# A change to a kernel

A Trainium2 kernel in raw Bass. Each change is traced through the code before it is run; then its result is given, and at the end why.

## The inputs

From the reference program:

~~~python
kernel_name = 'mk_cond_resid_d4_seqx_r8_8ac655'
~~~

The reference program's inputs, by name, type and shape:

~~~text
x: float32 [8, 128, 512]
condB_coeff: float32 [8]
itok_B_0_2: int32 [8]
itok_B_14_62: int32 [8]
itok_B_3_7: int32 [8]
mask_Bx4096x4096_ik1: int32 [8, 512, 512]
L0_cond_W: float32 [512, 512]
L0_cond_b: float32 [512]
L1_cond_W: float32 [512, 512]
L1_cond_lora_A: float32 [5, 512, 32]
L1_cond_lora_B_w: float32 [512, 32]
L2_cond_W: float32 [512, 512]
L2_cond_b: float32 [512]
L2_cond_lora_A: float32 [64, 512, 16]
L2_cond_lora_B: float32 [64, 512, 16]
L3_cond_A: float32 [8, 512, 16]
L3_cond_B: float32 [8, 16, 512]
~~~

## The kernel

This version passes the check below.

~~~python
from contextlib import ExitStack
import concourse.bass as bass
from concourse import mybir
P = 128
F32 = mybir.dt.float32
F32R = mybir.dt.float32r
I32 = mybir.dt.int32
ALU = mybir.AluOpType
ACT = mybir.ActivationFunctionType
def lora_stack_kernel(nc, x, coeff, idx1, idx2, idx3, mask, w0, b0, w1, a1, b1, w2, b2, a2, bm2, a3, bm3, consts, out):
    B, S, D = x.shape
    C = D // P
    NPAIR = B // 2
    R1 = a1.shape[2]
    R2 = a2.shape[2]
    R3 = bm3.shape[1]
    Q = 4
    SCALE1, SCALE2 = 0.5, 2.0
    W2B = 2 * S
    assert S == P and R1 * Q == P and 2 * R2 * Q == P and 2 * R3 * Q == P
    groups = [("x", 0), ("x", 1)] + [("w0", c) for c in range(C)]
    groups += [("w1", 0), ("w1", 1), ("x1", 0), ("w1", 2), ("w1", 3), ("b1", 0), ("x1", 1)]
    FIRST = len(groups)
    for p in range(NPAIR):
        more = p + 1 < NPAIR
        fill1 = [[("x", 2 * p + 2)] * more, [("b2", p)], [("a3", p)], [("b3", p)]]
        fill2 = [[("x1", 2 * p + 2)] * more, [("x", 2 * p + 3)] * more, [], []]
        for o in range(C):
            groups += fill1[o] + [("w2", o)] * (p == 0)
        for o in range(C):
            groups += fill2[o]
        groups += [("x1", 2 * p + 3)] * more
    number = {g: n for n, g in enumerate(groups)}
    slot = [n % (4 if n < FIRST else 2) for n in range(len(groups))]
    last_user = [max([m for m in range(n) if slot[m] == slot[n]], default=None) for n in range(len(groups))]
    split_number = {g: n for n, g in enumerate([g for g in groups if g[0] != "w0"])}
    low_number = {(layer, p): 3 * p + layer - 1 for p in range(NPAIR) for layer in (1, 2, 3)}
    raws = [("w", 0), ("m", 0), ("m", 1), ("w", 1), ("w", 2)] + [("m", b) for b in range(2, B)]
    RAW = 4
    raw_number = {g: n for n, g in enumerate(raws)}
    with ExitStack() as ctx:
        def sb(name, shape, dt=F32):
            return ctx.enter_context(nc.sbuf_tensor(name, shape, dt))
        def ps(name, shape):
            return ctx.enter_context(nc.psum_tensor(name, shape, F32))
        def sem(name):
            return ctx.enter_context(nc.semaphore(name))
        ident = sb("ident", [P, P])[:, :]
        pairmask = sb("pairmask", [P, W2B])[:, :]
        ident_r = sb("ident_r", [P, P], F32R)
        idx_sb = sb("idx_sb", [1, 3 * B], I32)
        coeff_sb = sb("coeff_sb", [P, B])
        coeff2 = sb("coeff2", [P, B])
        ncoeff = sb("ncoeff", [P, B])
        xsum = sb("xsum", [P, B])
        b0_sb = sb("b0_sb", [P, D])
        b2_sb = sb("b2_sb", [P, C])
        junk = sb("junk", [P, D], mybir.dt.bfloat16)
        raw = [sb(f"raw{i}", [P, C, D]) for i in range(RAW)]
        x_in = [sb(f"x_in{i}", [P, 2, D]) for i in range(2)]
        a1_in = sb("a1_in", [P, C, 4, R1])
        a2_in = sb("a2_in", [P, C, 4, R2])
        bm2_in = sb("bm2_in", [P, C, 4, R2])
        a3_in = sb("a3_in", [P, C, 4, R3])
        bm3_in = sb("bm3_in", [2 * R3, 2, D])
        b1_in = sb("b1_in", [P, C, R1])
        turn_b = sb("turn_b", [P, C, Q, 2 * R2])
        turn_a = sb("turn_a", [P, C, Q, 2 * R3])
        w0t = sb("w0t", [P, C, D])
        w1t = [sb(f"w1t_{s}", [P, C, D], F32R) for s in ("hi", "lo")]
        w2t = [sb(f"w2t_{s}", [P, C, D], F32R) for s in ("hi", "lo")]
        e_hi_sb = [sb(f"e_hi{i}", [P, C, D], F32R) for i in range(2)]
        e_sum_sb = [sb(f"e_sum{i}", [P, C, D]) for i in range(2)]
        e_lo_sb = [sb(f"e_lo{i}", [P, C, D], F32R) for i in range(2)]
        xt = [[sb(f"xt{i}_{s}", [P, C, S], F32R) for s in ("hi", "lo")] for i in range(2)]
        x1_sb = [sb(f"x1_{i}", [P, D]) for i in range(2)]
        x1t = [sb(f"x1t_{s}", [P, C, W2B], F32R) for s in ("hi", "lo")]
        x2t = [sb(f"x2t_{s}", [P, C, W2B], F32R) for s in ("hi", "lo")]
        x3t = [sb(f"x3t_{s}", [P, C, W2B], F32R) for s in ("hi", "lo")]
        a1_st = sb("a1_st", [P, C, 2, Q, R1], F32R)
        a2_st = sb("a2_st", [P, C, Q, 2 * R2], F32R)
        b3_st = sb("b3_st", [P, C, Q, 2 * R3], F32R)
        b1_st = sb("b1_st", [P, D], F32R)
        b2_st = sb("b2_st", [P, D], F32R)
        a3_st = sb("a3_st", [P, D], F32R)
        low_sb = sb("low_sb", [P, W2B], F32R)
        out_sb = [sb(f"out_sb{i}", [P, D]) for i in range(2)]
        ps_a = [ps(f"ps_a{i}", [P, D]) for i in range(2)]
        ps_lt = [ps(f"ps_l{i}", [P, C, P]) for i in range(2)]
        ps_t = [ps(f"ps_t{i}", [P, C, P]) for i in range(2)] + ps_lt
        ps_l = [t[:, :, :].rearrange("p c q -> p (c q)")[:, 0:W2B] for t in ps_lt]
        ps_low = ps("ps_low", [P, D])
        ps_o = ps("ps_o", [P, D])
        ident_in = sem("ident_in")
        pairmask_in = sem("pairmask_in")
        coeff_in = sem("coeff_in")
        bias_in = sem("bias_in")
        idx_in = sem("idx_in")
        raw_in = [[sem(f"raw{i}_in{h}") for h in range(2)] for i in range(RAW)]
        x_arrived = [sem(f"x_arrived{i}") for i in range(2)]
        b1_arrived = sem("b1_arrived")
        picked = [sem(f"picked{p}") for p in range(NPAIR)]
        diag_added = [sem(f"diag{k}_added") for k in range(3)]
        ident_ready = sem("ident_ready")
        coeff_ready = sem("coeff_ready")
        staged = sem("staged")
        a1_hi = sem("a1_hi")
        a2_hi = sem("a2_hi")
        a1_done = sem("a1_done")
        a2_done = sem("a2_done")
        xsum_done = sem("xsum_done")
        tr_ready = sem("tr_ready")
        tr_hi = sem("tr_hi")
        tr_done = sem("tr_done")
        e_sum = sem("e_sum")
        e_hi = sem("e_hi")
        e_lo = [sem("e_lo_dve"), sem("e_lo_pool")]
        a_ready = sem("a_ready")
        x1_done = sem("x1_done")
        low_ready = sem("low_ready")
        low_hi = sem("low_hi")
        low_done = sem("low_done")
        l_ready = sem("l_ready")
        l_hi = sem("l_hi")
        l_done = sem("l_done")
        o_ready = sem("o_ready")
        o_done = sem("o_done")
        out_sent = [sem(f"out_sent{i}") for i in range(2)]
        block = ctx.enter_context(nc.Block())
        @block.sync
        def _(sp):
            def load_raw(kind, n):
                i = raw_number[kind, n]
                if i >= RAW:
                    was, m = raws[i - RAW]
                    if was == "m":
                        sp.wait_ge(e_sum, 2 * m + 2)
                    else:
                        sp.wait_ge(tr_ready, number[f"w{m}", C - 1] + 1)
                if kind == "w":
                    src, dst = (w0, w1, w2)[n], raw[i % RAW][:, :, :]
                else:
                    src, dst = mask[n], raw[i % RAW][:, :, :].bitcast(I32)
                for h in range(2):
                    part = slice(2 * h, 2 * h + 2)
                    sp.dma_start(dst[:, part, :], src.rearrange("(c p) n -> p c n", p=P)[:, part, :])\
                      .then_inc(raw_in[i % RAW][h], 16)
            def load_x(p):
                if p >= 2:
                    sp.wait_ge(tr_ready, number["x", 2 * p - 3] + 1)
                    sp.wait_ge(xsum_done, 2 * p - 2)
                sp.dma_start(x_in[p % 2][:, :, :],
                             x[2 * p:2 * p + 2].rearrange("b s d -> s b d")).then_inc(x_arrived[p % 2], 16)
            def pick(p):
                if p >= 2:
                    sp.wait_ge(tr_ready, number["b3", p - 2] + 1)
                    sp.wait_ge(staged, 2 * p - 1)
                    sp.wait_ge(a1_done, 2 * p - 2)
                    sp.wait_ge(a2_done, p - 1)
                for b in (2 * p, 2 * p + 1):
                    def index(k, n):
                        return sp.value_load(idx_sb[0:1, k * B + b:k * B + b + 1], min_val=0, max_val=n - 1)
                    i1 = index(0, a1.shape[0])
                    sp.dma_start(a1_in[:, :, b % 4, :],
                                 a1[bass.ds(i1, 1)].rearrange("l (c p) r -> p (l c) r", p=P)).then_inc(picked[p], 16)
                    i2 = index(1, a2.shape[0])
                    sp.dma_start(a2_in[:, :, b % 4, :],
                                 a2[bass.ds(i2, 1)].rearrange("l (c p) r -> p (l c) r", p=P)).then_inc(picked[p], 16)
                    sp.dma_start(bm2_in[:, :, b % 4, :],
                                 bm2[bass.ds(i2, 1)].rearrange("l (p c) r -> p (l c) r", p=P)).then_inc(picked[p], 16)
                    i3 = index(2, a3.shape[0])
                    sp.dma_start(a3_in[:, :, b % 4, :],
                                 a3[bass.ds(i3, 1)].rearrange("l (p c) r -> p (l c) r", p=P)).then_inc(picked[p], 16)
                    sp.dma_start(bm3_in[R3 * (b % 2):R3 * (b % 2) + R3, p % 2, :],
                                 bm3[bass.ds(i3, 1)].rearrange("l r i -> (l r) i")).then_inc(picked[p], 16)
            sp.dma_start(ident, consts[:, 0:P]).then_inc(ident_in, 16)
            load_x(0)
            load_raw("w", 0)
            load_raw("m", 0)
            for k, src in enumerate((idx1, idx2, idx3)):
                sp.dma_start(idx_sb[0:1, k * B:(k + 1) * B], src.rearrange("(a n) -> a n", a=1)).then_inc(idx_in, 16)
            load_raw("m", 1)
            load_raw("w", 1)
            sp.dma_start(b1_in[:, :, :], b1.rearrange("(p c) r -> p c r", p=P)).then_inc(b1_arrived, 16)
            sp.wait_ge(idx_in, 48)
            pick(0)
            load_raw("w", 2)
            load_x(1)
            load_raw("m", 2)
            pick(1)
            load_raw("m", 3)
            for p in range(NPAIR):
                if p + 2 < NPAIR:
                    load_x(p + 2)
                    load_raw("m", 2 * p + 4)
                    pick(p + 2)
                    load_raw("m", 2 * p + 5)
                for b in (2 * p, 2 * p + 1):
                    sp.wait_ge(o_done, b + 1)
                    sp.dma_start(out[b], out_sb[b % 2][:, :]).then_inc(out_sent[b % 2], 16)
            for i in range(2):
                sp.wait_ge(out_sent[i], 16 * NPAIR)
        @block.gpsimd
        def _(pool):
            def diagonal(k):
                i = raw_number["w", k]
                for c in range(C):
                    if c % 2 == 0:
                        pool.wait_ge(raw_in[i % RAW][c // 2], 16 * (i // RAW + 1))
                    d = raw[i % RAW][:, c, c * P:(c + 1) * P]
                    nc.gpsimd.tensor_tensor(d, d, ident, ALU.add).then_inc(diag_added[k], 1)
            def e_rest(b):
                pool.wait_ge(e_hi, 2 * b + 2)
                part = slice(C // 2, C)
                nc.gpsimd.tensor_tensor(e_lo_sb[b % 2][:, part, :], e_sum_sb[b % 2][:, part, :],
                                        e_hi_sb[b % 2][:, part, :].bitcast(F32), ALU.subtract).then_inc(e_lo[1], 1)
            def a1_rest(p):
                for b in range(2):
                    pool.wait_ge(a1_hi, 2 * p + b + 1)
                    nc.gpsimd.tensor_tensor(a1_st[:, :, b, Q - 1, :], a1_in[:, :, p % 2 * 2 + b, :],
                                            a1_st[:, :, b, 0, :].bitcast(F32), ALU.subtract).then_inc(a1_done, 1)
            def a2_rest(p):
                pool.wait_ge(a2_hi, p + 1)
                src = a2_in[:, :, p % 2 * 2:p % 2 * 2 + 2, :].rearrange("p c b r -> p c (b r)")
                nc.gpsimd.tensor_tensor(a2_st[:, :, Q - 1, :], src, a2_st[:, :, 0, :].bitcast(F32),
                                        ALU.subtract).then_inc(a2_done, 1)
            pool.dma_start(coeff_sb[:, :], coeff.partition_broadcast(P)).then_inc(coeff_in, 16)
            pool.wait_ge(raw_in[raw_number["m", 0]][1], 16)
            pool.dma_start(pairmask, consts[:, P:P + W2B]).then_inc(pairmask_in, 16)
            pool.dma_start(b0_sb[:, :], b0.partition_broadcast(P)).then_inc(bias_in, 16)
            pool.dma_start(b2_sb[:, :], b2.rearrange("(c p) -> p c", p=P),
                           allow_slow_non_contiguous=True).then_inc(bias_in, 16)
            pool.wait_ge(ident_in, 16)
            e_rest(0)
            e_rest(1)
            a1_rest(0)
            diagonal(2)
            a2_rest(0)
            e_rest(2)
            for p in range(NPAIR - 1):
                e_rest(2 * p + 3)
                a1_rest(p + 1)
                if 2 * p + 4 < B:
                    e_rest(2 * p + 4)
                a2_rest(p + 1)
        @block.tensor
        def _(pe):
            def group(g, blocks):
                n = number[g]
                was = last_user[n]
                if was is not None:
                    if groups[was][0] == "w0":
                        pe.wait_ge(tr_hi, was + 1)
                    else:
                        pe.wait_ge(tr_done, split_number[groups[was]] + 1)
                for m, cols, src in blocks:
                    last = pe.transpose(ps_t[slot[n]][0:m, cols[0], 0:cols[1]], src, ident[0:cols[1], 0:cols[1]])
                last.then_inc(tr_ready, 1)
            def x_turn(b):
                pe.wait_ge(x_arrived[b // 2 % 2], 16 * (b // 4 + 1))
                group(("x", b), [(P, (c, P), x_in[b // 2 % 2][:, b % 2, c * P:(c + 1) * P]) for c in range(C)])
            def w_turn(k, c):
                r = raw[raw_number["w", k] % RAW]
                if c == 0:
                    for h in range(2):
                        pe.wait_ge(raw_in[raw_number["w", k] % RAW][h], 16 * (raw_number["w", k] // RAW + 1))
                pe.wait_ge(diag_added[k], c + 1)
                group((f"w{k}", c), [(P, (o, P), r[:, o, c * P:(c + 1) * P]) for o in range(C)])
            def x1_turn(b):
                pe.wait_ge(x1_done, b + 1)
                group(("x1", b), [(P, (c, P), x1_sb[b % 2][:, c * P:(c + 1) * P]) for c in range(C)])
            def columns_turn(name, p, src):
                pe.wait_ge(staged, {"b1": 1, "b2": 2 * p + 2, "a3": 2 * p + 3}[name])
                group((name, p), [(P, (c, P), src[:, c, :, :]) for c in range(C)])
            def b3_turn(p):
                pe.wait_ge(picked[p], 16 * 10)
                group(("b3", p), [(P, (c, 2 * R3), bm3_in[:, p % 2, c * P:(c + 1) * P]) for c in range(C)])
            def natural(b, fill=None):
                pe.wait_ge(tr_done, split_number["x", b] + 1)
                if b >= 2:
                    pe.wait_ge(x1_done, b - 1)
                if b % 2 == 0 and b >= 4:
                    pe.wait_ge(o_done, b - 2)
                xh, xl = xt[b % 2]
                eh, el = e_hi_sb[b % 2], e_lo_sb[b % 2]
                for c in range(C):
                    if c % 2 == 0:
                        pe.wait_ge(e_hi, 2 * b + c // 2 + 1)
                    pe.matmul(ps_a[b % 2][:, :], xh[:, c, :], eh[:, c, :], start=(c == 0), stop=False)
                    pe.matmul(ps_a[b % 2][:, :], xl[:, c, :], eh[:, c, :], start=False, stop=False)
                if fill:
                    fill()
                for c in range(C):
                    if c % 2 == 0:
                        pe.wait_ge(e_lo[c // 2], b + 1)
                    last = pe.matmul(ps_a[b % 2][:, :], xh[:, c, :], el[:, c, :], start=False, stop=(c == C - 1))
                last.then_inc(a_ready, 1)
            def low(layer, p, src, stack):
                n = low_number[layer, p]
                if n:
                    pe.wait_ge(low_done, n)
                if layer == 1:
                    for b in range(2):
                        if b == 1:
                            pe.wait_ge(tr_done, split_number["x1", 2 * p + 1] + 1)
                        for c in range(C):
                            for s in range(2):
                                last = pe.matmul(ps_low[:, b * S:(b + 1) * S], stack[:, c, b, :, :],
                                                 src[s][:, c, b * S:b * S + S],
                                                 start=(c == 0 and s == 0), stop=(c == C - 1 and s == 1))
                else:
                    for c in range(C):
                        pe.wait_ge(l_done, 8 * p + 4 * (layer - 2) + c + 1)
                        for s in range(2):
                            last = pe.matmul(ps_low[:, 0:W2B], stack[:, c, :, :], src[s][:, c, :],
                                             start=(c == 0 and s == 0), stop=(c == C - 1 and s == 1))
                last.then_inc(low_ready, 1)
            def turned(layer, p, src, w, second, fill):
                f = 2 * p + layer - 1
                for o in range(C):
                    if 4 * f + o >= 2:
                        pe.wait_ge(l_done, 4 * f + o - 1)
                    cols = slice(o * P, (o + 1) * P)
                    for c in range(C):
                        pe.matmul(ps_l[o % 2], w[0][:, c, cols], src[0][:, c, :], start=(c == 0), stop=False)
                        pe.matmul(ps_l[o % 2], w[0][:, c, cols], src[1][:, c, :], start=False, stop=False)
                        pe.matmul(ps_l[o % 2], w[1][:, c, cols], src[0][:, c, :], start=False, stop=False)
                    if o == 0:
                        pe.wait_ge(low_done, low_number[layer, p] + 1)
                    pe.matmul(ps_l[o % 2], second[:, cols], low_sb[:, :], start=False, stop=True)\
                        .then_inc(l_ready, 1)
                    fill(o)
            def layer1(p):
                def fill(o):
                    if o == 0 and p + 1 < NPAIR:
                        x_turn(2 * p + 2)
                    if o == 1:
                        columns_turn("b2", p, turn_b)
                    if o == 2:
                        columns_turn("a3", p, turn_a)
                    if o == 3:
                        b3_turn(p)
                    if p == 0:
                        w_turn(2, o)
                pe.wait_ge(tr_done, split_number["x1", 2 * p] + 1)
                pe.wait_ge(a1_done, 2 * p + 2)
                low(1, p, x1t, a1_st)
                turned(1, p, x1t, w1t, b1_st, fill)
            def layer2(p):
                def fill(o):
                    if o == 0 and p + 1 < NPAIR:
                        x1_turn(2 * p + 2)
                    if o == 1 and p + 1 < NPAIR:
                        x_turn(2 * p + 3)
                pe.wait_ge(tr_done, split_number["b3", p] + 1)
                if p == 0:
                    pe.wait_ge(tr_done, split_number["w2", C - 1] + 1)
                pe.wait_ge(a2_done, p + 1)
                low(2, p, x2t, a2_st)
                turned(2, p, x2t, w2t, b2_st, fill)
            def layer3(p):
                low(3, p, x3t, b3_st)
                banks = (ps_o, ps_a[0])
                if p:
                    pe.wait_ge(o_done, 2 * p)
                pe.wait_ge(x1_done, min(2 * p + 3, B))
                for b in range(2):
                    for c in range(C):
                        for s in range(2):
                            pe.matmul(banks[b][:, c * P:(c + 1) * P], x3t[s][:, c, b * S:(b + 1) * S], ident_r[:, :],
                                      start=(c == 0 and s == 0), stop=False, skip_group_check=True)
                if p + 1 < NPAIR:
                    x1_turn(2 * p + 3)
                pe.wait_ge(low_done, low_number[3, p] + 1)
                for b in range(2):
                    pe.matmul(banks[b][:, :], low_sb[:, b * S:(b + 1) * S], a3_st[:, :], start=False, stop=True,
                              skip_group_check=True).then_inc(o_ready, 1)
            pe.wait_ge(ident_in, 16)
            x_turn(0)
            x_turn(1)
            for c in range(C):
                w_turn(0, c)
            natural(0)
            def fill():
                w_turn(1, 0)
                w_turn(1, 1)
                x1_turn(0)
                w_turn(1, 2)
            natural(1, fill)
            w_turn(1, 3)
            columns_turn("b1", 0, turn_b)
            x1_turn(1)
            pe.wait_ge(ident_ready, 1)
            for p in range(NPAIR):
                layer1(p)
                if p + 1 < NPAIR:
                    natural(2 * p + 2)
                layer2(p)
                if p + 1 < NPAIR:
                    natural(2 * p + 3)
                layer3(p)
        @block.scalar
        def _(act):
            def round_group(g, dst, view=None, scale=1.0):
                act.wait_ge(tr_ready, number[g] + 1)
                src = ps_t[slot[number[g]]][:, :, :] if view is None else view(ps_t[slot[number[g]]])
                act.activation(dst, src, ACT.Copy, scale=scale).then_inc(tr_hi, 1)
            def x_sum(b):
                act.wait_ge(x_arrived[b // 2 % 2], 16 * (b // 4 + 1))
                act.wait_ge(coeff_ready, 2)
                if b:
                    act.wait_ge(xsum_done, b)
                act.activation(junk[:, :], x_in[b // 2 % 2][:, b % 2, :], ACT.Copy, scale=ncoeff[:, b:b + 1],
                               accum_out=xsum[:, b:b + 1]).then_inc(xsum_done, 1)
            def x_round(b):
                if b >= 2:
                    act.wait_ge(a_ready, b - 1)
                round_group(("x", b), xt[b % 2][0][:, :, :])
            def e_round(b, h):
                act.wait_ge(e_sum, 2 * b + h + 1)
                if b >= 2:
                    act.wait_ge(a_ready, b - 1)
                part = slice(2 * h, 2 * h + 2)
                act.activation(e_hi_sb[b % 2][:, part, :], e_sum_sb[b % 2][:, part, :], ACT.Copy).then_inc(e_hi, 1)
            def x1_round(b):
                round_group(("x1", b), x1t[0][:, :, (b % 2) * S:(b % 2 + 1) * S])
            def natural_order(t):
                return t[:, :, :].rearrange("k c q -> k q c")
            def b2_round(p):
                round_group(("b2", p), b2_st[:, :].rearrange("k (q c) -> k q c", c=C), natural_order, SCALE2)
            def a3_round(p):
                round_group(("a3", p), a3_st[:, :].rearrange("k (q c) -> k q c", c=C), natural_order)
            def b3_round(p):
                round_group(("b3", p), b3_st[:, :, 0:Q - 1, :],
                            lambda t: t[:, :, 0:2 * R3].unsqueeze(2).broadcast_to([P, C, Q - 1, 2 * R3]))
            def block_round(layer, p, o):
                act.wait_ge(l_ready, 8 * p + 4 * (layer - 1) + o + 1)
                if layer == 1:
                    act.activation(x2t[0][:, o, :], ps_l[o % 2], ACT.Copy).then_inc(l_hi, 1)
                else:
                    act.activation(x3t[0][:, o, :], ps_l[o % 2], ACT.Identity, bias=b2_sb[:, o:o + 1])\
                       .then_inc(l_hi, 1)
            def outs(p):
                for b in range(2):
                    act.wait_ge(o_ready, 2 * p + b + 1)
                    if p:
                        act.wait_ge(out_sent[b], 16 * p)
                    act.activation(out_sb[b][:, :], (ps_o, ps_a[0])[b][:, :], ACT.Copy).then_inc(o_done, 1)
            def stage(dst, src, last_group):
                if last_group:
                    act.wait_ge(tr_ready, number[last_group] + 1)
                act.activation(dst[:, :, :, :], src.unsqueeze(2).broadcast_to([P, C, Q, 2 * R2]), ACT.Copy)\
                   .then_inc(staged, 1)
            def pair_of(t, p):
                return t[:, :, p % 2 * 2:p % 2 * 2 + 2, :].rearrange("p c b r -> p c (b r)")
            def adapters_stage(p):
                act.wait_ge(picked[p], 16 * 10)
                stage(turn_b, pair_of(bm2_in, p), ("b2", p - 1) if p else ("b1", 0))
                stage(turn_a, pair_of(a3_in, p), ("a3", p - 1) if p else None)
            def a1_stack(p):
                act.wait_ge(picked[p], 16 * 10)
                if p:
                    act.wait_ge(low_ready, low_number[1, p - 1] + 1)
                for b in range(2):
                    act.activation(a1_st[:, :, b, 0:Q - 1, :],
                                   a1_in[:, :, p % 2 * 2 + b, :].unsqueeze(2).broadcast_to([P, C, Q - 1, R1]),
                                   ACT.Copy).then_inc(a1_hi, 1)
            def a2_stack(p):
                act.wait_ge(picked[p], 16 * 10)
                if p:
                    act.wait_ge(low_ready, low_number[2, p - 1] + 1)
                act.activation(a2_st[:, :, 0:Q - 1, :],
                               pair_of(a2_in, p).unsqueeze(2).broadcast_to([P, C, Q - 1, 2 * R2]),
                               ACT.Copy).then_inc(a2_hi, 1)
            act.wait_ge(ident_in, 16)
            act.activation(ident_r[:, :], ident, ACT.Copy).then_inc(ident_ready, 1)
            def w_round(k, w, c):
                round_group((f"w{k}", c), w[:, c, :].rearrange("p (o q) -> p o q", o=C))
            x_round(0)
            x_round(1)
            for c in range(C):
                w_round(0, w0t, c)
            for b in range(2):
                for h in range(2):
                    e_round(b, h)
                x_sum(b)
            act.wait_ge(b1_arrived, 16)
            stage(turn_b, b1_in[:, :, :], None)
            w_round(1, w1t[0], 0)
            w_round(1, w1t[0], 1)
            x1_round(0)
            w_round(1, w1t[0], 2)
            a1_stack(0)
            w_round(1, w1t[0], 3)
            round_group(("b1", 0), b1_st[:, :].rearrange("k (q c) -> k q c", c=C), natural_order, SCALE1)
            x1_round(1)
            adapters_stage(0)
            a2_stack(0)
            act.wait_ge(bias_in, 32)
            for p in range(NPAIR):
                more = p + 1 < NPAIR
                block_round(1, p, 0)
                if more:
                    x_round(2 * p + 2)
                if p == 0:
                    w_round(2, w2t[0], 0)
                block_round(1, p, 1)
                b2_round(p)
                if p == 0:
                    w_round(2, w2t[0], 1)
                    e_round(2, 0)
                elif more:
                    e_round(2 * p + 3, 0)
                block_round(1, p, 2)
                a3_round(p)
                if p == 0:
                    w_round(2, w2t[0], 2)
                    e_round(2, 1)
                block_round(1, p, 3)
                b3_round(p)
                if p == 0:
                    w_round(2, w2t[0], 3)
                elif more:
                    e_round(2 * p + 3, 1)
                if more:
                    x_sum(2 * p + 2)
                if p == 0:
                    e_round(3, 0)
                if more:
                    adapters_stage(p + 1)
                    a1_stack(p + 1)
                block_round(2, p, 0)
                if more:
                    x1_round(2 * p + 2)
                if p == 0:
                    e_round(3, 1)
                block_round(2, p, 1)
                if more:
                    x_round(2 * p + 3)
                if 0 < p and 2 * p + 4 < B:
                    e_round(2 * p + 4, 0)
                block_round(2, p, 2)
                block_round(2, p, 3)
                if p == 0:
                    e_round(4, 0)
                elif 2 * p + 4 < B:
                    e_round(2 * p + 4, 1)
                if more:
                    x_sum(2 * p + 3)
                    a2_stack(p + 1)
                    x1_round(2 * p + 3)
                outs(p)
                if p == 0:
                    e_round(4, 1)
        @block.vector
        def _(dve):
            def rest_group(g, dst, hi, view=None, scale=1.0):
                dve.wait_ge(tr_hi, number[g] + 1)
                src = ps_t[slot[number[g]]][:, :, :] if view is None else view(ps_t[slot[number[g]]])
                if scale == 1.0:
                    op = dve.tensor_tensor(dst, src, hi.bitcast(F32), ALU.subtract)
                else:
                    op = dve.scalar_tensor_tensor(dst, src, scale, hi.bitcast(F32), ALU.mult, ALU.subtract)
                op.then_inc(tr_done, 1)
            def x_rest(b):
                rest_group(("x", b), xt[b % 2][1][:, :, :], xt[b % 2][0][:, :, :])
            def e_build(b, h):
                i = raw_number["m", b]
                dve.wait_ge(raw_in[i % RAW][h], 16 * (i // RAW + 1))
                part = slice(2 * h, 2 * h + 2)
                if b >= 2:
                    dve.wait_ge(e_lo[h], b - 1)
                dve.scalar_tensor_tensor(e_sum_sb[b % 2][:, part, :], raw[i % RAW][:, part, :].bitcast(I32),
                                         coeff2[:, b:b + 1], w0t[:, part, :], ALU.mult, ALU.add).then_inc(e_sum, 1)
            def e_rest(b):
                dve.wait_ge(e_hi, 2 * b + 1)
                part = slice(0, C // 2)
                dve.tensor_tensor(e_lo_sb[b % 2][:, part, :], e_sum_sb[b % 2][:, part, :],
                                  e_hi_sb[b % 2][:, part, :].bitcast(F32), ALU.subtract).then_inc(e_lo[0], 1)
            def x1_take(b):
                dve.wait_ge(a_ready, b + 1)
                dve.wait_ge(xsum_done, b + 1)
                if b >= 2:
                    dve.wait_ge(tr_ready, number["x1", b - 2] + 1)
                dve.scalar_tensor_tensor(x1_sb[b % 2][:, :], ps_a[b % 2][:, :], xsum[:, b:b + 1], b0_sb[:, :],
                                         ALU.add, ALU.add).then_inc(x1_done, 1)
            def x1_rest(b):
                cols = slice((b % 2) * S, (b % 2 + 1) * S)
                rest_group(("x1", b), x1t[1][:, :, cols], x1t[0][:, :, cols])
            def natural_order(rows):
                return lambda t: t[rows, :, :].rearrange("k c q -> k q c")
            def third_rows(t, g, scale):
                rows = slice(2 * R1, 3 * R1)
                part = t[rows, :].rearrange("k (q c) -> k q c", c=C)
                rest_group(g, part, part, natural_order(rows), scale)
            def b3_rest(p):
                rest_group(("b3", p), b3_st[:, :, Q - 1, :], b3_st[:, :, 0, :], lambda t: t[:, :, 0:2 * R3])
            def low_take(layer, p):
                n = low_number[layer, p]
                dve.wait_ge(low_ready, n + 1)
                rows = slice(R1, 2 * R1)
                if layer == 1:
                    dve.tensor_copy(low_sb[:, :], ps_low[:, 0:W2B]).then_inc(low_hi, 1)
                    dve.wait_ge(low_hi, n + 1)
                    dve.tensor_tensor(low_sb[rows, :], ps_low[rows, 0:W2B], low_sb[rows, :].bitcast(F32),
                                      ALU.subtract).then_inc(low_done, 1)
                    return
                if n == 1:
                    dve.wait_ge(pairmask_in, 16)
                dve.tensor_tensor(low_sb[:, :], ps_low[:, 0:W2B], pairmask, ALU.mult).then_inc(low_hi, 1)
                dve.wait_ge(low_hi, n + 1)
                for b in range(2):
                    cols = slice(b * S, (b + 1) * S)
                    last = dve.scalar_tensor_tensor(low_sb[rows, cols], ps_low[rows, cols],
                                                    pairmask[rows, b * S:b * S + 1], low_sb[rows, cols].bitcast(F32),
                                                    ALU.mult, ALU.subtract)
                last.then_inc(low_done, 1)
            def block_rest(layer, p, o):
                dve.wait_ge(l_hi, 8 * p + 4 * (layer - 1) + o + 1)
                if layer == 1:
                    dve.tensor_tensor(x2t[1][:, o, :], ps_l[o % 2], x2t[0][:, o, :].bitcast(F32),
                                      ALU.subtract).then_inc(l_done, 1)
                else:
                    dve.scalar_tensor_tensor(x3t[1][:, o, :], ps_l[o % 2], b2_sb[:, o:o + 1],
                                             x3t[0][:, o, :].bitcast(F32), ALU.add, ALU.subtract).then_inc(l_done, 1)
            def w_rest(k, w, c):
                rest_group((f"w{k}", c), w[1][:, c, :].rearrange("p (o q) -> p o q", o=C),
                           w[0][:, c, :].rearrange("p (o q) -> p o q", o=C))
            def diagonal(k):
                i = raw_number["w", k]
                for c in range(C):
                    if c % 2 == 0:
                        dve.wait_ge(raw_in[i % RAW][c // 2], 16 * (i // RAW + 1))
                    d = raw[i % RAW][:, c, c * P:(c + 1) * P]
                    dve.tensor_tensor(d, d, ident, ALU.add).then_inc(diag_added[k], 1)
            dve.wait_ge(coeff_in, 16)
            dve.tensor_scalar(ncoeff[:, :], coeff_sb[:, :], -1.0, None, ALU.mult).then_inc(coeff_ready, 1)
            dve.tensor_scalar(coeff2[:, :], coeff_sb[:, :], 2.0, None, ALU.mult).then_inc(coeff_ready, 1)
            dve.wait_ge(coeff_ready, 2)
            dve.wait_ge(ident_in, 16)
            x_rest(0)
            diagonal(0)
            x_rest(1)
            for b in range(2):
                for h in range(2):
                    if b == 0:
                        dve.wait_ge(tr_hi, number["w0", 2 * h + 1] + 1)
                    e_build(b, h)
                e_rest(b)
            diagonal(1)
            dve.wait_ge(bias_in, 32)
            x1_take(0)
            w_rest(1, w1t, 0)
            w_rest(1, w1t, 1)
            x1_rest(0)
            x1_take(1)
            w_rest(1, w1t, 2)
            w_rest(1, w1t, 3)
            third_rows(b1_st, ("b1", 0), SCALE1)
            x1_rest(1)
            for p in range(NPAIR):
                more = p + 1 < NPAIR
                low_take(1, p)
                block_rest(1, p, 0)
                if more:
                    x_rest(2 * p + 2)
                if p == 0:
                    w_rest(2, w2t, 0)
                    e_build(2, 0)
                elif more:
                    e_build(2 * p + 3, 0)
                block_rest(1, p, 1)
                third_rows(b2_st, ("b2", p), SCALE2)
                if p == 0:
                    w_rest(2, w2t, 1)
                    e_build(2, 1)
                block_rest(1, p, 2)
                third_rows(a3_st, ("a3", p), 1.0)
                if p == 0:
                    w_rest(2, w2t, 2)
                    e_rest(2)
                elif more:
                    e_build(2 * p + 3, 1)
                block_rest(1, p, 3)
                b3_rest(p)
                if p == 0:
                    w_rest(2, w2t, 3)
                    e_build(3, 0)
                elif more:
                    e_rest(2 * p + 3)
                if more:
                    x1_take(2 * p + 2)
                low_take(2, p)
                if p == 0:
                    e_build(3, 1)
                block_rest(2, p, 0)
                if more:
                    x1_rest(2 * p + 2)
                if 0 < p and 2 * p + 4 < B:
                    e_build(2 * p + 4, 0)
                block_rest(2, p, 1)
                if more:
                    x_rest(2 * p + 3)
                if p == 0:
                    e_rest(3)
                block_rest(2, p, 2)
                if 0 < p and 2 * p + 4 < B:
                    e_build(2 * p + 4, 1)
                block_rest(2, p, 3)
                if p == 0:
                    e_build(4, 0)
                elif 2 * p + 4 < B:
                    e_rest(2 * p + 4)
                if more:
                    x1_take(2 * p + 3)
                low_take(3, p)
                if more:
                    x1_rest(2 * p + 3)
                if p == 0:
                    e_build(4, 1)
                    e_rest(4)
_INS = ["x", "condB_coeff", "itok_B_0_2", "itok_B_14_62", "itok_B_3_7", "mask_Bx4096x4096_ik1",
        "L0_cond_W", "L0_cond_b", "L1_cond_W", "L1_cond_lora_A", "L1_cond_lora_B_w",
        "L2_cond_W", "L2_cond_b", "L2_cond_lora_A", "L2_cond_lora_B", "L3_cond_A", "L3_cond_B"]
def kernel(**inputs):
    import numpy as _np
    import concourse.bacc as _bacc
    from concourse import mybir as _mybir
    from concourse.bass_utils import run_bass_kernel_spmd as _run
    nc = _bacc.Bacc("TRN2", target_bir_lowering=False, num_devices=1)
    arrays, args = {}, []
    for name in _INS:
        a = _np.ascontiguousarray(inputs[name])
        arrays[f"in_{name}_dram"] = a
        args.append(nc.dram_tensor(f"in_{name}_dram", a.shape, _mybir.dt.from_np(a.dtype), kind="ExternalInput").ap())
    rows, half = _np.arange(128) // 16 % 2, _np.arange(256) // 128
    consts = _np.concatenate([_np.eye(128, dtype=_np.float32),
                              (rows[:, None] == half[None, :]).astype(_np.float32)], axis=1)
    arrays["consts_dram"] = _np.ascontiguousarray(consts)
    args.append(nc.dram_tensor("consts_dram", consts.shape, _mybir.dt.float32, kind="ExternalInput").ap())
    args.append(nc.dram_tensor("out_dram", (8, 128, 512), _mybir.dt.float32, kind="ExternalOutput").ap())
    lora_stack_kernel(nc, *args)
    r = _run(nc, [arrays], core_ids=[0])
    return r.results[0]["out_dram"]
~~~

## The check

Each version is built for the chip and then run in the instruction-level simulator with its race detector on. The run must end, and the outputs must be finite and agree with the reference within bounds. A version can fail by a data race, a semaphore race, a deadlock, NaN or inf, wrong values, a read of memory that it has not written, or a refusal by the build. The simulator fills memory that was never written with NaN and refuses most reads of bytes that still belong to an earlier tile.

## Change 1, to the kernel above

~~~diff
--- before.py
+++ after.py
@@ -47,7 +47,6 @@
             return ctx.enter_context(nc.semaphore(name))
         ident = sb("ident", [P, P])[:, :]
         pairmask = sb("pairmask", [P, W2B])[:, :]
-        ident_r = sb("ident_r", [P, P], F32R)
         idx_sb = sb("idx_sb", [1, 3 * B], I32)
         coeff_sb = sb("coeff_sb", [P, B])
         coeff2 = sb("coeff2", [P, B])
@@ -76,6 +75,7 @@
         x1_sb = [sb(f"x1_{i}", [P, D]) for i in range(2)]
         x1t = [sb(f"x1t_{s}", [P, C, W2B], F32R) for s in ("hi", "lo")]
         x2t = [sb(f"x2t_{s}", [P, C, W2B], F32R) for s in ("hi", "lo")]
+        x3t_whole = sb("x3t_whole", [P, C, W2B])
         x3t = [sb(f"x3t_{s}", [P, C, W2B], F32R) for s in ("hi", "lo")]
         a1_st = sb("a1_st", [P, C, 2, Q, R1], F32R)
         a2_st = sb("a2_st", [P, C, Q, 2 * R2], F32R)
@@ -101,7 +101,7 @@
         b1_arrived = sem("b1_arrived")
         picked = [sem(f"picked{p}") for p in range(NPAIR)]
         diag_added = [sem(f"diag{k}_added") for k in range(3)]
-        ident_ready = sem("ident_ready")
+        x3_kept = sem("x3_kept")
         coeff_ready = sem("coeff_ready")
         staged = sem("staged")
         a1_hi = sem("a1_hi")
@@ -316,10 +316,11 @@
                                              start=(c == 0 and s == 0), stop=(c == C - 1 and s == 1))
                 last.then_inc(low_ready, 1)
             def turned(layer, p, src, w, second, fill):
-                f = 2 * p + layer - 1
                 for o in range(C):
-                    if 4 * f + o >= 2:
-                        pe.wait_ge(l_done, 4 * f + o - 1)
+                    if (layer == 1) == (o >= 2):
+                        pe.wait_ge(l_done, 8 * p + o - 1 + 4 * (layer - 1))
+                    elif p or layer == 2:
+                        pe.wait_ge(x3_kept, C * p + o - 1)
                     cols = slice(o * P, (o + 1) * P)
                     for c in range(C):
                         pe.matmul(ps_l[o % 2], w[0][:, c, cols], src[0][:, c, :], start=(c == 0), stop=False)
@@ -366,9 +367,10 @@
                 pe.wait_ge(x1_done, min(2 * p + 3, B))
                 for b in range(2):
                     for c in range(C):
-                        for s in range(2):
-                            pe.matmul(banks[b][:, c * P:(c + 1) * P], x3t[s][:, c, b * S:(b + 1) * S], ident_r[:, :],
-                                      start=(c == 0 and s == 0), stop=False, skip_group_check=True)
+                        if b == 0:
+                            pe.wait_ge(x3_kept, C * p + c + 1)
+                        pe.matmul(banks[b][:, c * P:(c + 1) * P], x3t_whole[:, c, b * S:(b + 1) * S], ident,
+                                  is_transpose=True, start=(c == 0), stop=False, skip_group_check=True)
                 if p + 1 < NPAIR:
                     x1_turn(2 * p + 3)
                 pe.wait_ge(low_done, low_number[3, p] + 1)
@@ -390,7 +392,6 @@
             w_turn(1, 3)
             columns_turn("b1", 0, turn_b)
             x1_turn(1)
-            pe.wait_ge(ident_ready, 1)
             for p in range(NPAIR):
                 layer1(p)
                 if p + 1 < NPAIR:
@@ -438,8 +439,12 @@
                 if layer == 1:
                     act.activation(x2t[0][:, o, :], ps_l[o % 2], ACT.Copy).then_inc(l_hi, 1)
                 else:
-                    act.activation(x3t[0][:, o, :], ps_l[o % 2], ACT.Identity, bias=b2_sb[:, o:o + 1])\
-                       .then_inc(l_hi, 1)
+                    if p and o == 0:
+                        act.wait_ge(o_ready, 2 * p)
+                    act.activation(x3t_whole[:, o, :], ps_l[o % 2], ACT.Identity, bias=b2_sb[:, o:o + 1])\
+                       .then_inc(x3_kept, 1)
+                    act.wait_ge(x3_kept, C * p + o + 1)
+                    act.activation(x3t[0][:, o, :], x3t_whole[:, o, :], ACT.Copy).then_inc(l_hi, 1)
             def outs(p):
                 for b in range(2):
                     act.wait_ge(o_ready, 2 * p + b + 1)
@@ -472,8 +477,6 @@
                 act.activation(a2_st[:, :, 0:Q - 1, :],
                                pair_of(a2_in, p).unsqueeze(2).broadcast_to([P, C, Q - 1, 2 * R2]),
                                ACT.Copy).then_inc(a2_hi, 1)
-            act.wait_ge(ident_in, 16)
-            act.activation(ident_r[:, :], ident, ACT.Copy).then_inc(ident_ready, 1)
             def w_round(k, w, c):
                 round_group((f"w{k}", c), w[:, c, :].rearrange("p (o q) -> p o q", o=C))
             x_round(0)
@@ -541,12 +544,13 @@
                     e_round(2 * p + 4, 0)
                 block_round(2, p, 2)
                 block_round(2, p, 3)
+                if more:
+                    x_sum(2 * p + 3)
                 if p == 0:
                     e_round(4, 0)
                 elif 2 * p + 4 < B:
                     e_round(2 * p + 4, 1)
                 if more:
-                    x_sum(2 * p + 3)
                     a2_stack(p + 1)
                     x1_round(2 * p + 3)
                 outs(p)
@@ -621,8 +625,8 @@
                     dve.tensor_tensor(x2t[1][:, o, :], ps_l[o % 2], x2t[0][:, o, :].bitcast(F32),
                                       ALU.subtract).then_inc(l_done, 1)
                 else:
-                    dve.scalar_tensor_tensor(x3t[1][:, o, :], ps_l[o % 2], b2_sb[:, o:o + 1],
-                                             x3t[0][:, o, :].bitcast(F32), ALU.add, ALU.subtract).then_inc(l_done, 1)
+                    dve.tensor_tensor(x3t[1][:, o, :], x3t_whole[:, o, :], x3t[0][:, o, :].bitcast(F32),
+                                      ALU.subtract).then_inc(l_done, 1)
             def w_rest(k, w, c):
                 rest_group((f"w{k}", c), w[1][:, c, :].rearrange("p (o q) -> p o q", o=C),
                            w[0][:, c, :].rearrange("p (o q) -> p o q", o=C))
@@ -661,6 +665,8 @@
             for p in range(NPAIR):
                 more = p + 1 < NPAIR
                 low_take(1, p)
+                if p == 1:
+                    e_rest(4)
                 block_rest(1, p, 0)
                 if more:
                     x_rest(2 * p + 2)
@@ -718,7 +724,6 @@
                     x1_rest(2 * p + 3)
                 if p == 0:
                     e_build(4, 1)
-                    e_rest(4)
 _INS = ["x", "condB_coeff", "itok_B_0_2", "itok_B_14_62", "itok_B_3_7", "mask_Bx4096x4096_ik1",
         "L0_cond_W", "L0_cond_b", "L1_cond_W", "L1_cond_lora_A", "L1_cond_lora_B_w",
         "L2_cond_W", "L2_cond_b", "L2_cond_lora_A", "L2_cond_lora_B", "L3_cond_A", "L3_cond_B"]
~~~

### Trace

**Step 1, the hunks in order.** Shapes: B=8, S=128, D=512, C=4, NPAIR=4, W2B=256, R1=32, R2=R3=16.
- `ident_r` goes; `x3t_whole` [128,4,256] fp32 arrives.
- Semaphore `ident_ready` becomes `x3_kept`.
- `turned`: the waits guarding `ps_l[o % 2]` split between `l_done` and `x3_kept`.
- `layer3`: sixteen fp32r matmuls become eight `is_transpose` matmuls from `x3t_whole`, into `ps_o` and `ps_a[0]`.
- Tensor queue: `pe.wait_ge(ident_ready, 1)` goes.
- `block_round`, layer 2: writes `x3t_whole`, then copies it to `x3t[0]`.
- Scalar queue: the `ident_r` activation and its `ident_in` wait go.
- `x_sum(2p+3)` moves ahead of `e_round(4,0)` or `e_round(2p+4,1)`.
- `block_rest`, layer 2: reads `x3t_whole` instead of PSUM.
- `e_rest(4)` on Vector moves from the end of p=0 to after `low_take(1,1)`.

**Step 2, space.** Growth is 4096−512 bytes, and the total is large, so it is summed per partition.
- Constants, coefficients, biases, indices and `junk`: 4848.
- `raw` 32768, giving 37616; `x_in` 8192, 45808.
- Adapter inputs 2048+3·1024+4096+512, 55536; `turn_a` and `turn_b` 4096, 59632.
- `w0t`, `w1t`, `w2t` 40960, 100592; `e_hi`, `e_sum`, `e_lo` 49152, 149744.
- `xt` 8192, `x1_sb` 4096, 162032; `x1t`, `x2t`, `x3t` 24576, 186608.
- `x3t_whole` 4096, 190704; `a1_st`, `a2_st`, `b3_st` 8192, 198896.
- `b1_st`, `b2_st`, `a3_st` 6144, `low_sb` 1024, `out_sb` 4096: 210160.

The Trainium skill's SBUF page gives about 208 KiB usable, 212992 bytes. About 2.8 KiB remain, which leaves room for padding of the few small tensors.

**Step 3, `turned`.** Who last read the bank that block o overwrites? In layer 1 it is Vector, through `block_rest`. In layer 2 only Scalar now reads `ps_l`, in the `x3t_whole` activation that increments `x3_kept`.
- Layer 1, o=2 and 3: `(layer == 1) == (o >= 2)` holds. The wait is `l_done >= 8p+o-1`, so 8p+1 and 8p+2: blocks 0 and 1 of the same layer.
- Layer 2, o=0 and 1: the condition holds as False == False. The wait is 8p+3 and 8p+4, which are layer-1 blocks 2 and 3.
- Layer 2, o=2 and 3: `x3_kept >= 4p+1` and `4p+2`, blocks 0 and 1 of this layer.
- Layer 1, p≥1, o=0 and 1: `x3_kept >= 4p-1` and `4p`. For p=1 these are 3 and 4, blocks 2 and 3 of pair 0; for p=3 they are 11 and 12.
- p=0, layer 1, o<2: no wait. The banks were `ps_t[2]` and `ps_t[3]` earlier, only for n<FIRST=13, so n=2,3,6,7,10,11. Group 11 is `b1`, in slot 3; group 10 is `("w1",3)`, in slot 2. `layer1(0)` first waits for `tr_done` of `("x1",0)`, group 8, and `low` waits for `("x1",1)`, group 12. Vector increments `tr_done` in that order, so 10 and 11 are finished.

`b1`'s Vector read covers a subset of rows but follows `tr_hi`, so Scalar's read is finished too. Every bank reuse has its wait.

**Step 4, `x3t_whole` as a new buffer.** First write: Scalar, block 0 of pair 0. Readers are Scalar's copy after `act.wait_ge(x3_kept, C * p + o + 1)`, Vector after `l_hi`, and TensorE after `x3_kept >= 4p+c+1` at b=0. The b=1 reads follow all four waits.

Can pair p overwrite it early? At p=1 Scalar waits `o_ready >= 2`. Both increments sit on the low-rank matmuls after pair 0's eight transposes, and the Trainium skill's TensorE page says MATMULs complete in program order. Vector's readers precede `l_done`, which `low(3, p-1)` waits for, hence also `o_ready`. Scalar's own copies precede `l_hi`. The same holds at p=3 with `o_ready >= 6`.

Could that wait deadlock? `outs(p-1)`, earlier on the same queue, already waited for `o_ready` 2p. It adds no new edge.

**Step 5, counts.** `l_hi` still rises once per block: 8p+4+o+1 matches `block_rest`. `l_done` still reaches 8p+8, which `low(3, p)` needs. `x3_kept` has a single incrementing engine, 16 in all, so no wait can be met by another engine's increment.

**Step 6, the transposes.** Is each operand legal and defined? `x3t_whole` and `ident` are both fp32, the output is fp32 in PSUM, 128×128 into `[:, c*P:(c+1)*P]`; TensorE waits for `ident_in` at its start. `out = in.T @ identity` puts the data first, as the call does, giving S rows by 128 features: the layout the former products gave. The transpose is of the whole fp32 value, so dropping hi and lo halves costs nothing.

Does accumulation survive? `start=(c == 0)` clears the bank's bits; c=1..3 find clear bits and overwrite their own columns. The closing matmul with `low_sb`, `start=False`, must find set bits over 512 columns. The PSUM page's rule that transposes clear bits and never add is stated for 1- and 2-byte elements; an fp32 transpose did set its bits. Thus the closing matmul adds. The page does not say separately that an fp32 transpose without `first_mm` leaves other columns' bits alone, so some risk remains here, along with whether the builder takes `is_transpose` with `start=False`.

Bank waits are kept: `o_done >= 2p` covers Scalar's reads of both banks, `x1_done` covers Vector's reads of `ps_a[0]`.

**Step 7, removed `ident_r`.** Its only reader was the replaced matmul. Scalar never reads `ident` elsewhere, so its lost wait guarded nothing else.

**Step 8, `x_sum` move.** `xsum_done` order stays 0,1,2,3,… At p=0 `x_sum(3)` needs `x_arrived[1]`, `coeff_ready` and `xsum_done >= 3`, none depending on `e_round(4,0)`. `junk` rewrites stay ordered by `xsum_done`.

**Step 9, `e_rest(4)` move.** Order on `e_lo[0]` remains 0..4 and then 5 later in p=1. It needs `e_hi >= 9`, from `e_round(4,0)`, which awaits `e_sum` 9 (`e_build(4,0)`, in p=0) and `a_ready >= 3` (natural(2), finished in p=0). That `a_ready` wait also frees `e_lo_sb[0]`.

Does the new predecessor block it? `low_take(1,1)` needs `low(1,1)`, issued before `natural(4)`, the first consumer of `e_lo[0] >= 5`. `low(1,1)` wants `x1` 2 and 3, and `a1_done` 4; GpSimd issues `a1_rest(1)` before its own `e_rest(4)`. `e_build(5,0)` wants `e_lo[0] >= 4`, already reached, and `e_build(6,0)` comes later than the fifth increment. No cycle forms.

**Step 10, Vector operands.** The new `tensor_tensor` has two SBUF inputs, both starting at partition 0, so the different-quadrant hazard does not arise. The `b2_sb` bias is now added once, on Scalar, after `bias_in` 32.

**Step 11, weighing.** No certain fault was found. The riskiest new access is the accumulation over fp32 transposes in `ps_o` and `ps_a[0]`; `start=(c == 0)` with disjoint columns closes it, given fp32 bit setting. The riskiest new reuse, `x3t_whole`, is closed by `act.wait_ge(o_ready, 2 * p)`. The forecast is a pass, with wrong values or a builder refusal at the transposes as the residual risk.

Verdict before the run: it passes the check (chance of passing: 83 in 100).

### Result

The version passed the check.

## Why change 1 passed

A near version failed with a data race:

~~~text
PsumBankConflict: PSUM bank conflict (core 0): DVE READ(ps_l0) and the earlier Activation READ(ps_l0) both use PSUM bank 2, partitions 0-31, and nothing orders them: the earlier instruction is Activation instruction #47 and engine DVE is only synchronized with Activation instructions through #46.
Prior Instruction I-1753 : ACT Activation out=[dt.float32@x3t_whole_set:[[1024, 128], [1, 256]]] in=[dt.float32@ps_l0_set:[[512, 128], [1, 256]], dt.float32@b2_sb_set:[[4, 128], [1, 1]], 1, 0] func=ActivationFunctionType.Identity  update:S[x3_kept]++1
[cut]
~~~

From that version to this one:

~~~diff
--- before.py
+++ after.py
@@ -317,12 +317,9 @@
                 last.then_inc(low_ready, 1)
             def turned(layer, p, src, w, second, fill):
-                f = 2 * p + layer - 1
                 for o in range(C):
-                    if 4 * f + o >= 2:
-                        pe.wait_ge(l_done, 4 * f + o - 1)
-                    if layer == 2 and o >= 2:
+                    if (layer == 1) == (o >= 2):
+                        pe.wait_ge(l_done, 8 * p + o - 1 + 4 * (layer - 1))
+                    elif p or layer == 2:
                         pe.wait_ge(x3_kept, C * p + o - 1)
-                    if layer == 1 and p and o < 2:
-                        pe.wait_ge(x3_kept, C * p + o - 2)
                     cols = slice(o * P, (o + 1) * P)
                     for c in range(C):
@@ -443,10 +440,10 @@
                     act.activation(x2t[0][:, o, :], ps_l[o % 2], ACT.Copy).then_inc(l_hi, 1)
                 else:
-                    act.activation(x3t[0][:, o, :], ps_l[o % 2], ACT.Identity, bias=b2_sb[:, o:o + 1])\
-                       .then_inc(l_hi, 1)
                     if p and o == 0:
                         act.wait_ge(o_ready, 2 * p)
                     act.activation(x3t_whole[:, o, :], ps_l[o % 2], ACT.Identity, bias=b2_sb[:, o:o + 1])\
                        .then_inc(x3_kept, 1)
+                    act.wait_ge(x3_kept, C * p + o + 1)
+                    act.activation(x3t[0][:, o, :], x3t_whole[:, o, :], ACT.Copy).then_inc(l_hi, 1)
             def outs(p):
                 for b in range(2):
@@ -629,6 +626,6 @@
                                       ALU.subtract).then_inc(l_done, 1)
                 else:
-                    dve.scalar_tensor_tensor(x3t[1][:, o, :], ps_l[o % 2], b2_sb[:, o:o + 1],
-                                             x3t[0][:, o, :].bitcast(F32), ALU.add, ALU.subtract).then_inc(l_done, 1)
+                    dve.tensor_tensor(x3t[1][:, o, :], x3t_whole[:, o, :], x3t[0][:, o, :].bitcast(F32),
+                                      ALU.subtract).then_inc(l_done, 1)
             def w_rest(k, w, c):
                 rest_group((f"w{k}", c), w[1][:, c, :].rearrange("p (o q) -> p o q", o=C),
~~~

The place most easily broken is PSUM bank sharing in `ps_l`. The change gives layer 2 a second product, `x3t_whole`, next to `x3t[0]`. Only one engine may be in the bank at a time, even for two reads. That rule comes from the message, and the Trainium skill's PSUM page agrees: a ScalarE read with a VectorE read on one bank and quadrant collides.

In the near version Scalar read `ps_l[o % 2]` twice. The first activation wrote `x3t[0]` and incremented `l_hi`; the second wrote `x3t_whole` and incremented `x3_kept`. Vector's `block_rest` waited only for `l_hi`, then read `ps_l[o % 2]` itself. The message names the pair: DVE READ(ps_l0) against Activation #47, whose output is `x3t_whole`, with Vector synchronized only through #46, likely the `x3t[0]` activation.

Here Scalar reads the bank once. `act.wait_ge(x3_kept, C * p + o + 1)` precedes the SBUF copy that increments `l_hi`, and Vector's line becomes `dve.tensor_tensor(x3t[1][:, o, :], x3t_whole[:, o, :], ...`. Vector no longer touches the bank in layer 2. TensorE reuses it after `x3_kept` for layer-2 blocks and after `l_done` for layer-1 blocks.

The trace in hindsight. The forecast was right. Step 3 decided it: "In layer 2 only Scalar now reads `ps_l`", which removes the pair that collided in the near version; step 4 orders the SBUF readers instead. The recount gives 210160 bytes, `x3_kept` reaching 16, and layer-1 waits of 4p-1 and 4p, as written.

The result settles two doubts left open in steps 2 and 6: the buffers fit, and the builder accepts `is_transpose=True` with `start=False`. In the simulator the closing `low_sb` matmul adds onto the transposed values. Whether an fp32 transpose without `first_mm` leaves other columns' bits alone on a chip was not run; step 6 rightly marked it as unstated.

To carry over. When a change adds a second PSUM read on one engine, check that the semaphore releasing another engine to that bank follows the last read, not the first; two reads of one bank and quadrant by ScalarE and VectorE also need an order.
